# Set-up semaphores split per engine; post-attention residual double-buffered per batch and archived by the Pool engine into the input's storage

A Trainium2 kernel in raw Bass, reviewed for correctness before it was run.

## The reference

~~~python
import numpy as np
import jax
import jax.numpy as jnp
def _softmax(x, axis=-1):
    return jax.nn.softmax(x, axis=axis)
def _gelu(x):
    return jax.nn.gelu(x, approximate=True)
def _silu(x):
    return jax.nn.silu(x)
def _sigmoid(x):
    return jax.nn.sigmoid(x)
def _layernorm(x, axis=-1, eps=1e-05):
    m = jnp.mean(x, axis=axis, keepdims=True)
    v = jnp.var(x, axis=axis, keepdims=True)
    return (x - m) / jnp.sqrt(v + eps)
def _scatter_add(tgt, idx, src, axis=0):
    return tgt.at[idx].add(src)
def _segment_sum(src, seg, n):
    return jax.ops.segment_sum(src, seg, n)
kernel_name = 'mk_seq_preln_d1_jaxref_r8_72a439'
def setup_inputs(seed: int=0):
    np.random.seed(seed)
    _w = jnp.asarray
    def _L0_attn_setup():
        import jax, jax.numpy as jnp
        import numpy as np
        B, N, D = (4, 512, 128)
        H, F = (16, 128)
        HD = D // H
        key = jax.random.key(seed)
        k1, k2, k3, k4, k5 = jax.random.split(key, 5)
        x = jax.random.normal(k1, (B, N, D), dtype=jnp.float32)
        W_qkv = jax.random.normal(k2, (3 * D, D), dtype=jnp.float32) * np.sqrt(2.0 / D)
        proj = jax.random.normal(k3, (H, HD, F), dtype=jnp.float32) / np.sqrt(HD)
        W_out = jax.random.normal(k4, (D, D), dtype=jnp.float32) * np.sqrt(2.0 / D)
        b_out = jnp.zeros((D,), dtype=jnp.float32)
        return {'x': x, 'W_qkv': W_qkv, 'proj': proj, 'W_out': W_out, 'b_out': b_out}
    _L0_attn_in = _L0_attn_setup()
    def _L0_ffn_setup():
        import jax, jax.numpy as jnp
        import numpy as np
        EMBED_DIM = 128
        HIDDEN_DIM = 512
        NUM_EXPERTS = 8
        TOP_K = 2
        key = jax.random.key(seed)
        ks = jax.random.split(key, 4)
        std1 = float(np.sqrt(2.0 / EMBED_DIM))
        std2 = float(np.sqrt(2.0 / HIDDEN_DIM))
        x = jax.random.normal(ks[0], (1, 256, EMBED_DIM), dtype=jnp.float32)
        w_router = jax.random.normal(ks[1], (EMBED_DIM, NUM_EXPERTS), dtype=jnp.float32) * 0.02
        w1 = jax.random.normal(ks[2], (NUM_EXPERTS, EMBED_DIM, HIDDEN_DIM), dtype=jnp.float32) * std1
        b1 = jnp.zeros((NUM_EXPERTS, HIDDEN_DIM), dtype=jnp.float32)
        w2 = jax.random.normal(ks[3], (NUM_EXPERTS, HIDDEN_DIM, EMBED_DIM), dtype=jnp.float32) * std2
        b2 = jnp.zeros((NUM_EXPERTS, EMBED_DIM), dtype=jnp.float32)
        return {'x': x, 'w_router': w_router, 'w1': w1, 'b1': b1, 'w2': w2, 'b2': b2}
    _L0_ffn_in = _L0_ffn_setup()
    _d = {'L0_attn_x': _L0_attn_in['x'], 'L0_attn_W_qkv': _L0_attn_in['W_qkv'], 'L0_attn_proj': _L0_attn_in['proj'], 'L0_attn_W_out': _L0_attn_in['W_out'], 'L0_attn_b_out': _L0_attn_in['b_out'], 'L0_ffn_w_router': _L0_ffn_in['w_router'], 'L0_ffn_w1': _L0_ffn_in['w1'], 'L0_ffn_b1': _L0_ffn_in['b1'], 'L0_ffn_w2': _L0_ffn_in['w2'], 'L0_ffn_b2': _L0_ffn_in['b2']}
    _x0 = _d['L0_attn_x']
    _d['L0_attn_x'] = jax.random.normal(jax.random.fold_in(jax.random.key(seed), 1), (8, 256, 128), dtype=_x0.dtype)
    del _x0
    return _d
def reference(L0_attn_x, L0_attn_W_qkv, L0_attn_proj, L0_attn_W_out, L0_attn_b_out, L0_ffn_w_router, L0_ffn_w1, L0_ffn_b1, L0_ffn_w2, L0_ffn_b2):
    def _L0_attn_ref(x, W_qkv, proj, W_out, b_out):
        import jax, jax.numpy as jnp
        import numpy as np
        B, N, D = (4, 512, 128)
        H, F = (16, 128)
        HD = D // H
        b, n, d = x.shape
        qkv = x @ W_qkv.T
        q, k, v = jnp.split(qkv, 3, axis=-1)
        reshp = lambda t: t.reshape(b, n, H, HD).transpose(0, 2, 1, 3)
        q, k, v = (reshp(q), reshp(k), reshp(v))
        q_p = jax.nn.elu(jnp.einsum('bhnd,hdf->bhnf', q, proj)) + 1.0
        k_p = jax.nn.elu(jnp.einsum('bhnd,hdf->bhnf', k, proj)) + 1.0
        kv = jnp.einsum('bhnf,bhnd->bhfd', k_p, v)
        attn = jnp.einsum('bhnf,bhfd->bhnd', q_p, kv)
        k_sum = k_p.sum(axis=2)
        z = 1.0 / (jnp.einsum('bhnf,bhf->bhn', q_p, k_sum) + 1e-08)
        attn = attn * z[..., None]
        attn = attn.transpose(0, 2, 1, 3).reshape(b, n, d)
        return attn @ W_out.T + b_out
    def _L0_ffn_ref(x, w_router, w1, b1, w2, b2):
        import jax, jax.numpy as jnp
        import numpy as np
        EMBED_DIM = 128
        HIDDEN_DIM = 512
        NUM_EXPERTS = 8
        TOP_K = 2
        orig_shape = x.shape
        xf = x.reshape(-1, EMBED_DIM)
        logits = xf @ w_router
        probs = jax.nn.softmax(logits, axis=-1)
        topk_w, topk_idx = jax.lax.top_k(probs, TOP_K)
        mask = jax.nn.one_hot(topk_idx, NUM_EXPERTS, dtype=xf.dtype)
        weights = jnp.sum(topk_w[..., None] * mask, axis=1)
        h = jnp.einsum('te,ieh->tih', xf, w1) + b1
        h = jax.nn.gelu(h)
        out = jnp.einsum('tih,ihe->tie', h, w2) + b2
        out = jnp.sum(out * weights[..., None], axis=1)
        return out.reshape(orig_shape)
    x = L0_attn_x
    x = x + _L0_attn_ref(_layernorm(x, axis=-1), L0_attn_W_qkv, L0_attn_proj, L0_attn_W_out, L0_attn_b_out)
    x = x + _L0_ffn_ref(_layernorm(x, axis=-1), L0_ffn_w_router, L0_ffn_w1, L0_ffn_b1, L0_ffn_w2, L0_ffn_b2)
    return x
_drawn_inputs = setup_inputs
def setup_inputs(seed=0):
    import zlib
    import numpy as np
    out = dict(_drawn_inputs(seed))
    spreads = {'L0_attn_b_out': (0.0, 0.1), 'L0_ffn_b1': (0.0, 0.377), 'L0_ffn_b2': (0.0, 0.378)}
    factors = {}
    for name, (base, spread) in spreads.items():
        noise = np.random.default_rng([zlib.crc32(name.encode()), seed]).standard_normal(out[name].shape)
        drawn = base * np.exp(spread * noise) if base else spread * noise
        out[name] = jnp.asarray(drawn.astype(out[name].dtype))
    for name, factor in factors.items():
        out[name] = (out[name] * factor).astype(out[name].dtype)
    return out
~~~

## The kernel before

This version failed with a data race:

~~~text
RaceCondition: Single-core race (core 0)
WRITE(v_z) without proper synchronization with prior op WRITE(v_z) which is DVE instruction #51, but this WRITE is only synchronized with DVE instructions through #41.
Prior Instruction I-445 : DVE Memset out=[dt.float32@v_z_set:[[2048, 128], [1, 2048]]] mode=Const constant=0  update:S[set_up]++1
Current Instruction I-245 :  PL TensorCopy out=[dt.float32@v_z_set:[[2048, 128], [256, 4], [32, 4], [1, 8]]] in=[dt.float32@v_all_set:[[2048, 128], [64, 4], [1, 32]]]  update:S[vz_done]++1
~~~

~~~python
from contextlib import ExitStack
import concourse.bass as bass
from concourse import mybir
F32 = mybir.dt.float32
F32R = mybir.dt.float32r
U32 = mybir.dt.uint32
ALU = mybir.AluOpType
ACT = mybir.ActivationFunctionType
AX = mybir.AxisListType
P = 128
D = 128
B, N = 8, 256
T = B * N // P
TPB = N // P
H, HD, F = 16, 8, 128
G = 4
HG = H // G
KS = 97
U = 16
RING = 4
FR = 8
SLOT = 16
CH = 4
TC = T // CH
E, HID = 8, 512
C = HID // P
GT = 512
NG = T * P // GT
EPS = 1e-5
CONSTS = 7
def build(nc, x, wqkvT, proj3, woT, bout, wr, w1, b1, w2, b2, ident, expert_no, pick, out):
    with ExitStack() as ctx:
        def sb(name, shape, dt=F32):
            return ctx.enter_context(nc.sbuf_tensor(name, shape, dt))
        def ps(name, shape):
            return ctx.enter_context(nc.psum_tensor(name, shape, F32))
        def sem(name):
            return ctx.enter_context(nc.semaphore(name))
        ident_s = sb("ident_s", [P, P])
        wqkvT_s = sb("wqkvT_s", [D, 3 * D])
        woT_s = sb("woT_s", [D, D])
        bout_s = sb("bout_s", [P, D])
        ones_row = sb("ones_row", [1, P])
        proj_raw = sb("proj_raw", [96, H * F])
        proj_st = sb("proj_st", [KS, H * F], F32R)
        wr_s = sb("wr_s", [D, E])
        w1_s = sb("w1_s", [D, E, HID])
        w2_s = sb("w2_s", [P, E, C, D])
        b1_s = sb("b1_s", [P, E, C])
        b2_s = sb("b2_s", [E, D])
        expert_no_s = sb("expert_no_s", [P, E])
        pick_s = sb("pick_s", [E, E, P])
        half_neg = sb("half_neg", [P, TC])
        eps_col = sb("eps_col", [P, 1])
        x_all = sb("x_all", [P, T, D])
        xb = sb("xb", [P, T, D])
        xn = sb("xn", [P, 2, TC, D])
        stats = sb("stats", [P, T, 6])
        mv = sb("mv", [P, T, 2])
        rstd = sb("rstd", [P, T])
        xnT = sb("xnT", [D, 2, TC * P])
        qk_hi = sb("qk_hi", [D, 2, T * P], F32R)
        qk_lo = sb("qk_lo", [D, 2, T * P], F32R)
        v_all = sb("v_all", [P, T, D])
        v_z = sb("v_z", [P, 2, TPB, H, 2 * SLOT])
        stack = sb("stack", [KS, 2, G, 2, N], F32R)
        exps = sb("exps", [P, RING, 512])
        feats = sb("feats", [P, FR, 512])
        kvT = sb("kvT", [P, 2 * F])
        kv_z = sb("kv_z", [F, H, 2 * SLOT])
        atT = sb("atT", [P, 2 * N])
        rden = sb("rden", [P, TPB * H])
        attn = sb("attn", [P, TPB, D])
        attnT = sb("attnT", [D, N])
        stats2 = sb("stats2", [P, TPB, 6])
        mv2 = sb("mv2", [P, TPB, 2])
        rstd2 = sb("rstd2", [P, TPB])
        x1 = sb("x1", [P, T, D])
        xn2 = sb("xn2", [P, TPB, D])
        xn2T = sb("xn2T", [D, T * P])
        lmax = sb("lmax", [P, T])
        lexp = sb("lexp", [P, T, E])
        lsum = sb("lsum", [P, T])
        probs = sb("probs", [P, T, E])
        top8 = sb("top8", [P, T, 8])
        topi = sb("topi", [P, T, 8], U32)
        topf = sb("topf", [P, T, 2])
        chosen = sb("chosen", [P, 2, T, E])
        gate = sb("gate", [P, T, E])
        gateT = sb("gateT", [E, T * P])
        gel = exps
        gs = feats
        yT = atT
        res = sb("res", [P, GT // P, D])
        feat_ps = ps("feat_ps", [P, RING, 512])
        kv_ps = ps("kv_ps", [P, 512])
        at_ps = ps("at_ps", [P, 512])
        mix_ps = ps("mix_ps", [P, 512])
        x_ps = ps("x_ps", [P, 512])
        consts_in = sem("consts_in")
        projw_in = sem("projw_in")
        ffw_in = sem("ffw_in")
        x_in = [sem("x_in_first"), sem("x_in_rest")]
        set_up = sem("set_up")
        proj_split = sem("proj_split")
        ln_stats = sem("ln_stats")
        ln_mv = sem("ln_mv")
        ln_veps = sem("ln_veps")
        ln_rstd = sem("ln_rstd")
        ln_xn = sem("ln_xn")
        xb_done = sem("xb_done")
        xnT_ps = sem("xnT_ps")
        xnT_sb = sem("xnT_sb")
        qk_mm = sem("qk_mm")
        v_mm = sem("v_mm")
        hi_done = sem("hi_done")
        lo_done = sem("lo_done")
        v_done = sem("v_done")
        feat_mm = sem("feat_mm")
        exp_done = sem("exp_done")
        feat_done = sem("feat_done")
        feat_used = sem("feat_used")
        vz_done = sem("vz_done")
        kvT_sb = sem("kvT_sb")
        kvz_ps = sem("kvz_ps")
        kvz_sb = sem("kvz_sb")
        atT_sb = sem("atT_sb")
        atok_ps = sem("atok_ps")
        den_done = sem("den_done")
        rden_done = sem("rden_done")
        attn_done = sem("attn_done")
        attnT_ps = sem("attnT_ps")
        attnT_sb = sem("attnT_sb")
        y_mm = sem("y_mm")
        x1_done = sem("x1_done")
        l2_stats = sem("l2_stats")
        l2_mv = sem("l2_mv")
        l2_veps = sem("l2_veps")
        l2_rstd = sem("l2_rstd")
        l2_xn = sem("l2_xn")
        xn2T_ps = sem("xn2T_ps")
        xn2T_sb = sem("xn2T_sb")
        logit_mm = sem("logit_mm")
        route = sem("route")
        lexp_done = sem("lexp_done")
        gateT_ps = sem("gateT_ps")
        gateT_sb = sem("gateT_sb")
        hid_mm = sem("hid_mm")
        gelu_done = sem("gelu_done")
        wb_mm = sem("wb_mm")
        gs_done = sem("gs_done")
        ex_mm = sem("ex_mm")
        yT_sb = sem("yT_sb")
        back_ps = sem("back_ps")
        res_done = sem("res_done")
        stored = sem("stored")
        dve_met = sem("dve_met")
        pool_met = sem("pool_met")
        sp_met = sem("sp_met")
        stack_in = [sem("stack_in_even"), sem("stack_in_odd")]
        lg_all = mix_ps[:, 0:T * E].rearrange("p (t e) -> p t e", e=E)
        zeros_in = 3
        block = ctx.enter_context(nc.Block())
        @block.sync
        def _(sp):
            xt = x.rearrange("(t p) d -> p t d", p=P)
            sp.dma_start(x_all[:, 0:4, :], xt[:, 0:4, :]).then_inc(x_in[0], 16)
            sp.dma_start(x_all[:, 4:T, :], xt[:, 4:T, :]).then_inc(x_in[1], 16)
            sp.dma_start(ident_s[:], ident).then_inc(consts_in, 16)
            sp.dma_start(wqkvT_s[:], wqkvT).then_inc(consts_in, 16)
            sp.dma_start(woT_s[:], woT).then_inc(consts_in, 16)
            sp.dma_start(bout_s[:], bout).then_inc(consts_in, 16)
            sp.dma_start(proj_raw[:], proj3).then_inc(projw_in, 16)
            sp.dma_start(wr_s[:], wr).then_inc(consts_in, 16)
            sp.dma_start(expert_no_s[:], expert_no).then_inc(consts_in, 16)
            sp.dma_start(pick_s[:], pick).then_inc(consts_in, 16)
            sp.dma_start(w1_s[:], w1.rearrange("e d h -> d e h")).then_inc(ffw_in, 16)
            sp.dma_start(w2_s[:], w2.rearrange("e (c p) d -> p e c d", p=P)).then_inc(ffw_in, 16)
            sp.dma_start(b1_s[:], b1).then_inc(ffw_in, 16)
            sp.dma_start(b2_s[:], b2).then_inc(ffw_in, 16)
            hi_v = qk_hi[:].bitcast(F32).rearrange("p s (b n) -> p s b n", n=N)
            lo_v = qk_lo[:].bitcast(F32).rearrange("p s (b n) -> p s b n", n=N)
            st = stack[:].bitcast(F32)
            def stack_batch(b, k, hi_rows, lo_rows):
                for g in range(G):
                    rows = slice(32 * g, 32 * g + 32)
                    for at, src in ((0, hi_rows), (32, lo_rows), (64, hi_rows)):
                        sp.dma_start(st[at:at + 32, k, g, :, :], src[rows]).then_inc(stack_in[k], 16)
            sp.wait_ge(hi_done, 1)
            sp.wait_ge(lo_done, 1)
            for b in range(2):
                stack_batch(b, b, hi_v[:, :, b, :], lo_v[:, :, b, :])
            hi_k = qk_hi[:].bitcast(F32).rearrange("p s (i k n) -> p s i k n", n=N, k=2)
            lo_k = qk_lo[:].bitcast(F32).rearrange("p s (i k n) -> p s i k n", n=N, k=2)
            with sp.Fori(1, B // 2) as i:
                for k in range(2):
                    sp.wait_ge(feat_mm, i * (2 * U) + (k - 1) * U)
                    sp.sem_inc(sp_met)
                    sp.wait_ge(hi_done, i + 1)
                    sp.sem_inc(sp_met)
                    sp.wait_ge(lo_done, i + 1)
                    sp.sem_inc(sp_met)
                    stack_batch(i, k, hi_k[:, :, i, k, :], lo_k[:, :, i, k, :])
            ot = out.rearrange("(g t p) d -> g p t d", p=P, t=GT // P)
            for g in range(NG):
                sp.wait_ge(res_done, g + 1)
                sp.dma_start(ot[g], res[:]).then_inc(stored, 16)
                sp.wait_ge(stored, 16 * (g + 1))
        def batches(eng, body):
            body(0, 0, 0, True, False, False)
            body(1, 1, 0, True, True, False)
            with eng.Fori(0, B // 2 - 1) as i:
                body(i * 2 + 2, 0, i + 1, True, True, True)
                body(i * 2 + 3, 1, i + 1, True, True, True)
            body(B, 0, B // 2, False, True, True)
            body(B + 1, 1, B // 2, False, False, True)
        def is_first(b):
            return isinstance(b, int) and b == 0
        xb_v = xb[:].rearrange("p (b j) d -> p b (j d)", j=TPB)
        x1_v = x1[:].rearrange("p (b j) d -> p b (j d)", j=TPB)
        xn2T_v = xn2T[:].rearrange("p (b n) -> p b n", n=N)
        @block.gpsimd
        def _(pool):
            pool.memset(ones_row[:], 1.0).then_inc(set_up, 1)
            pool.memset(half_neg[:], -0.5).then_inc(set_up, 1)
            for c in range(CH):
                ts = slice(c * TC, (c + 1) * TC)
                pool.wait_ge(ln_mv, TC * (c + 1))
                pool.tensor_scalar(rstd[:, ts], mv[:, ts, 1], EPS, None, ALU.add).then_inc(ln_veps, 1)
                pool.wait_ge(ln_veps, c + 1)
                pool.wait_ge(set_up, zeros_in)
                pool.tensor_tensor(rstd[:, ts], rstd[:, ts], half_neg[:], ALU.pow).then_inc(ln_rstd, 1)
            pool.wait_ge(consts_in, 16 * CONSTS)
            pool.tensor_tensor(xb[:], x_all[:], bout_s[:].rearrange("p (o d) -> p o d", o=1).to_broadcast((P, T, D)),
                               ALU.add).then_inc(xb_done, 1)
            v_src = v_all[:].rearrange("p (b j) (s l h d) -> p b l (j s) h d", j=TPB, s=2, l=2, h=HG)
            def body(b, k, r, units, tail, norm):
                if units:
                    pool.wait_ge(v_done, r + 1)
                    pool.sem_inc(pool_met)
                    if not (isinstance(b, int) and b < 2):
                        pool.wait_ge(feat_used, b * U - (2 * U - 8))
                        pool.sem_inc(pool_met)
                    for l in range(2):
                        dst = v_z[:, k, :, :, :].rearrange("p j (s l h) c -> p l (j s) h c", s=2, l=2)
                        pool.tensor_copy(dst[:, l, :, :, SLOT * l:SLOT * l + HD], v_src[:, b, l]).then_inc(vz_done, 1)
                if norm:
                    xv = x1_v[:, b - 2, :].rearrange("p (j d) -> p j d", j=TPB)
                    pool.wait_ge(l2_mv, b * 2 - 2)
                    pool.sem_inc(pool_met)
                    pool.tensor_scalar(rstd2[:], mv2[:, :, 1], EPS, None, ALU.add).then_inc(l2_veps, 1)
                    pool.wait_ge(l2_veps, b - 1)
                    pool.tensor_tensor(rstd2[:], rstd2[:], half_neg[:, 0:TPB], ALU.pow).then_inc(l2_rstd, 1)
                    pool.wait_ge(l2_rstd, b - 1)
                    pool.sem_inc(pool_met)
                    for j in range(TPB):
                        pool.tensor_scalar(xn2[:, j, :], xv[:, j, :], mv2[:, j, 0:1], rstd2[:, j:j + 1],
                                           ALU.subtract, ALU.mult).then_inc(l2_xn, 1)
            batches(pool, body)
        @block.vector
        def _(dve):
            dve.memset(stack[96:97, :, :, :, :].bitcast(F32), 1.0).then_inc(set_up, 1)
            def stats_of(c):
                for t in range(c * TC, (c + 1) * TC):
                    dve.bn_stats(stats[:, t, :], x_all[:, t, :]).then_inc(ln_stats, 1)
                dve.wait_ge(ln_stats, (c + 1) * TC)
                for t in range(c * TC, (c + 1) * TC):
                    dve.bn_aggr(mv[:, t, :], stats[:, t, :]).then_inc(ln_mv, 1)
            def norm_of(c):
                dve.wait_ge(ln_rstd, c + 1)
                if c >= 2:
                    dve.wait_ge(xnT_ps, c - 1)
                for j in range(TC):
                    t = c * TC + j
                    dve.tensor_scalar(xn[:, c % 2, j, :], x_all[:, t, :], mv[:, t, 0:1], rstd[:, t:t + 1],
                                      ALU.subtract, ALU.mult).then_inc(ln_xn, 1)
            def lo_of(c):
                dve.wait_ge(hi_done, c + 1)
                cs = slice(c * TC * P, (c + 1) * TC * P)
                dve.tensor_tensor(qk_lo[:, :, cs], feat_ps[:, 2 * (c % 2):2 * (c % 2) + 2, :],
                                  qk_hi[:, :, cs].bitcast(F32), ALU.subtract).then_inc(lo_done, 1)
            dve.wait_ge(x_in[0], 16)
            stats_of(0)
            dve.wait_ge(x_in[1], 16)
            stats_of(1)
            norm_of(0)
            stats_of(2)
            norm_of(1)
            stats_of(3)
            norm_of(2)
            lo_of(0)
            norm_of(3)
            dve.memset(v_z[:], 0.0).then_inc(set_up, 1)
            dve.memset(kv_z[:], 0.0).then_inc(set_up, 1)
            dve.memset(proj_st[96:97, :].bitcast(F32), 1.0).then_inc(set_up, 1)
            dve.wait_ge(projw_in, 16)
            dve.tensor_copy(proj_st[0:96, :], proj_raw[:]).then_inc(proj_split, 1)
            dve.wait_ge(proj_split, 1)
            dve.tensor_tensor(proj_st[64:96, :], proj_raw[64:96, :], proj_st[64:96, :].bitcast(F32),
                              ALU.subtract).then_inc(proj_split, 1)
            dve.wait_ge(set_up, 5)
            for l in range(2):
                ones_at = v_z[:].rearrange("p k j (s l h) c -> p l (k j s) h c", s=2, l=2)
                dve.memset(ones_at[:, l, :, :, SLOT * l + HD], 1.0).then_inc(set_up, 1)
            for c in range(1, CH):
                lo_of(c)
            by_head = mix_ps[:].rearrange("p (t c) -> p t c", c=SLOT)
            def body(b, k, r, units, tail, norm):
                for u in range(U):
                    if units:
                        dve.wait_ge(exp_done, b * U + (u + 1))
                        if not (isinstance(b, int) and b * U + u < FR):
                            dve.wait_ge(feat_used, b * U + (u + 1 - FR))
                        dve.scalar_tensor_tensor(out=feats[:, u % FR, :], in0=exps[:, u % RING, :], scalar=1.0,
                                                 in1=feat_ps[:, u % RING, :], op0=ALU.min, op1=ALU.max
                                                 ).then_inc(feat_done, 1)
                    if norm and u == 0:
                        dve.wait_ge(x1_done, b - 1)
                        dve.sem_inc(dve_met)
                        xv = x1_v[:, b - 2, :].rearrange("p (j d) -> p j d", j=TPB)
                        for j in range(TPB):
                            dve.bn_stats(stats2[:, j, :], xv[:, j, :]).then_inc(l2_stats, 1)
                    if norm and u == 1:
                        dve.wait_ge(l2_stats, b * 2 - 2)
                        dve.sem_inc(dve_met)
                        for j in range(TPB):
                            dve.bn_aggr(mv2[:, j, :], stats2[:, j, :]).then_inc(l2_mv, 1)
                    if tail and u == 6:
                        dve.wait_ge(atok_ps, b)
                        dve.tensor_scalar(rden[:], by_head[:, :, HD], 1e-8, None, ALU.add).then_inc(den_done, 1)
                        dve.wait_ge(den_done, b)
                        dve.reciprocal(rden[:], rden[:]).then_inc(rden_done, 1)
                        dve.wait_ge(rden_done, b)
                        dve.tensor_tensor(attn[:].rearrange("p j (h d) -> p (j h) d", d=HD), by_head[:, :, 0:HD],
                                          rden[:].rearrange("p (t o) -> p t o", o=1).to_broadcast((P, TPB * H, HD)),
                                          ALU.mult).then_inc(attn_done, 1)
                    if tail and u == 12:
                        dve.wait_ge(y_mm, b)
                        dve.tensor_tensor(x1_v[:, b - 1, :], mix_ps[:, 0:TPB * D], xb_v[:, b - 1, :],
                                          ALU.add).then_inc(x1_done, 1)
            dve.wait_ge(xb_done, 1)
            batches(dve, body)
            dve.wait_ge(logit_mm, T)
            step = 0
            def link(ins):
                nonlocal step
                step += 1
                ins.then_inc(route, 1)
                dve.wait_ge(route, step)
            link(dve.tensor_reduce(lmax[:], lg_all, AX.X, ALU.max))
            bc = lambda t: t.rearrange("p (t o) -> p t o", o=1).to_broadcast((P, T, E))
            link(dve.tensor_tensor(lexp[:], lg_all, bc(lmax[:]), ALU.subtract))
            dve.wait_ge(lexp_done, 1)
            link(dve.tensor_reduce(lsum[:], lexp[:], AX.X, ALU.add))
            link(dve.reciprocal(lsum[:], lsum[:]))
            link(dve.tensor_tensor(probs[:], lexp[:], bc(lsum[:]), ALU.mult))
            for t in range(T):
                ins = dve.max(top8[:, t, :], probs[:, t, :])
            link(ins)
            for t in range(T):
                ins = dve.max_index(topi[:, t, :], top8[:, t, :], probs[:, t, :])
            link(ins)
            link(dve.tensor_copy(topf[:], topi[:, :, 0:2]))
            en = expert_no_s[:].rearrange("p (o e) -> p o e", o=1).to_broadcast((P, T, E))
            for r in range(2):
                link(dve.tensor_tensor(chosen[:, r, :, :], en,
                                       topf[:, :, r:r + 1].to_broadcast((P, T, E)), ALU.is_equal))
            link(dve.tensor_tensor(chosen[:, 0, :, :], chosen[:, 0, :, :], chosen[:, 1, :, :], ALU.add))
            link(dve.tensor_tensor(gate[:], probs[:], chosen[:, 0, :, :], ALU.mult))
            dve.wait_ge(ffw_in, 64)
            for g in range(NG):
                n = g * E
                for e in range(E):
                    for c in range(C):
                        m = (n + e) * C + c
                        dve.wait_ge(gelu_done, m + 1)
                        dve.wait_ge(wb_mm, n + e + 1)
                        if m >= 4:
                            dve.wait_ge(ex_mm, m - 3)
                        dve.tensor_tensor(gs[:, c, :], gel[:, c, :], at_ps[:], ALU.mult).then_inc(gs_done, 1)
                dve.wait_ge(back_ps, g + 1)
                if g:
                    dve.wait_ge(stored, 16 * g)
                dve.tensor_tensor(res[:].rearrange("p t d -> p (t d)"), kv_ps[:],
                                  x1[:, 4 * g:4 * g + 4, :].rearrange("p t d -> p (t d)"),
                                  ALU.add).then_inc(res_done, 1)
        @block.scalar
        def _(act):
            def xnT_of(c):
                act.wait_ge(xnT_ps, c + 1)
                if c >= 2:
                    act.wait_ge(v_mm, c - 1)
                act.copy(xnT[:, c % 2, :], x_ps[:]).then_inc(xnT_sb, 1)
            def hi_of(c):
                act.wait_ge(qk_mm, c + 1)
                act.copy(qk_hi[:, :, c * TC * P:(c + 1) * TC * P],
                         feat_ps[:, 2 * (c % 2):2 * (c % 2) + 2, :]).then_inc(hi_done, 1)
            def v_of(c):
                act.wait_ge(v_mm, c + 1)
                act.copy(v_all[:, c * TC:(c + 1) * TC, :],
                         mix_ps[:].rearrange("p (t d) -> p t d", d=D)).then_inc(v_done, 1)
            xnT_of(0)
            for c in range(CH):
                hi_of(c)
                if c + 1 < CH:
                    xnT_of(c + 1)
                v_of(c)
            def body(b, k, r, units, tail, norm):
                for u in range(U):
                    if units:
                        act.wait_ge(feat_mm, b * U + (u + 1))
                        act.activation(exps[:, u % RING, :], feat_ps[:, u % RING, :], ACT.Exp,
                                       bias=-1.0).then_inc(exp_done, 1)
                    if tail and u == 5:
                        act.wait_ge(feat_used, b * U)
                        act.copy(atT[:], at_ps[:]).then_inc(atT_sb, 1)
                    if norm and u == 9:
                        act.wait_ge(xn2T_ps, b - 1)
                        act.copy(xn2T_v[:, b - 2, :], at_ps[:, N:2 * N]).then_inc(xn2T_sb, 1)
                    if units and u == 12:
                        act.wait_ge(feat_used, b * U + 8)
                        act.copy(kvT[:], kv_ps[:, 0:2 * F]).then_inc(kvT_sb, 1)
                    if tail and u == 12:
                        act.wait_ge(attnT_ps, b)
                        act.copy(attnT[:], at_ps[:, 0:N]).then_inc(attnT_sb, 1)
                    if units and u == 14:
                        act.wait_ge(kvz_ps, b + 1)
                        src = kv_ps[:, 2 * F:4 * F].rearrange("p (s h l c) -> p l s h c", s=2, h=HG, l=2)
                        dst = kv_z[:].rearrange("p (s l h) c -> p l s h c", s=2, l=2)
                        for l in range(2):
                            cp = act.copy(dst[:, l, :, :, SLOT * l:SLOT * l + SLOT], src[:, l])
                        cp.then_inc(kvz_sb, 1)
            act.wait_ge(set_up, 7)
            batches(act, body)
            act.wait_ge(route, 2)
            act.activation(lexp[:], lexp[:], ACT.Exp).then_inc(lexp_done, 1)
            act.wait_ge(ffw_in, 64)
            for g in range(NG):
                act.wait_ge(gateT_ps, g + 1)
                act.copy(gateT[:, g * GT:(g + 1) * GT], x_ps[0:E, :]
                         ).then_inc(gateT_sb, 1)
            for g in range(NG):
                for e in range(E):
                    for c in range(C):
                        m = (g * E + e) * C + c
                        act.wait_ge(hid_mm, m + 1)
                        if m >= 4:
                            act.wait_ge(gs_done, m - 3)
                        act.activation(gel[:, c, :], feat_ps[:, c, :], ACT.Gelu_apprx_tanh,
                                       bias=b1_s[:, e, c:c + 1]).then_inc(gelu_done, 1)
                act.wait_ge(ex_mm, (g + 1) * E * C)
                act.copy(yT[:], mix_ps[:]).then_inc(yT_sb, 1)
        @block.tensor
        def _(pe):
            pe.wait_ge(consts_in, 16 * CONSTS)
            def xnT_of(c):
                pe.wait_ge(ln_xn, TC * (c + 1))
                if c:
                    pe.wait_ge(xnT_sb, c)
                for j in range(TC):
                    mm = pe.transpose(x_ps[:, j * P:(j + 1) * P], xn[:, c % 2, j, :], ident_s[:])
                mm.then_inc(xnT_ps, 1)
            def qk_of(c):
                pe.wait_ge(xnT_sb, c + 1)
                if c >= 2:
                    pe.wait_ge(lo_done, c - 1)
                for s in range(2):
                    mm = pe.matmul(feat_ps[:, 2 * (c % 2) + s, :], wqkvT_s[:, s * D:(s + 1) * D], xnT[:, c % 2, :],
                                   start=True, stop=True)
                mm.then_inc(qk_mm, 1)
            def v_of(c):
                if c:
                    pe.wait_ge(v_done, c)
                for j in range(TC):
                    mm = pe.matmul(mix_ps[:, j * D:(j + 1) * D], xnT[:, c % 2, j * P:(j + 1) * P],
                                   wqkvT_s[:, 2 * D:3 * D], start=True, stop=True)
                mm.then_inc(v_mm, 1)
            xnT_of(0)
            for c in range(CH):
                qk_of(c)
                if c + 1 < CH:
                    xnT_of(c + 1)
                v_of(c)
            pe.wait_ge(proj_split, 2)
            pe.wait_ge(set_up, 7)
            pe.wait_ge(lo_done, CH)
            pe.wait_ge(v_done, CH)
            def feature(k, u):
                bank = u % RING
                if u < 8:
                    g, j = u // 2, u % 2
                    mm = pe.matmul(feat_ps[:, bank, :], stack[:, k, g, 1, j * P:(j + 1) * P],
                                   proj_st[:, g * 512:(g + 1) * 512], start=True, stop=True)
                else:
                    for h in (2 * (u - 8), 2 * (u - 8) + 1):
                        mm = pe.matmul(feat_ps[:, bank, (h % 2) * N:(h % 2 + 1) * N],
                                       proj_st[:, h * F:(h + 1) * F], stack[:, k, h // HG, 0, :],
                                       start=True, stop=True)
                mm.then_inc(feat_mm, 1)
            def kv_round(k, u):
                g, j = u // 2, u % 2
                for h in range(HG):
                    mm = pe.matmul(kv_ps[32 * h:32 * h + 32, (g // 2) * F:(g // 2 + 1) * F],
                                   v_z[:, k, j, HG * g + h, :], feats[:, u, h * F:(h + 1) * F],
                                   start=(g % 2 == 0 and j == 0), stop=(g % 2 == 1 and j == 1))
                mm.then_inc(feat_used, 1)
            def attn_round(g):
                for h in range(HG):
                    mm = pe.matmul(at_ps[32 * h:32 * h + 32, (g // 2) * N:(g // 2 + 1) * N],
                                   kv_z[:, HG * g + h, :], feats[:, 2 * g + h // 2, (h % 2) * N:(h % 2 + 1) * N],
                                   start=(g % 2 == 0), stop=(g % 2 == 1))
                mm.then_inc(feat_used, 2)
            def body(b, k, r, units, tail, norm):
                if units:
                    pe.wait_ge(stack_in[k], r * (12 * 16) + 12 * 16)
                for u in range(U):
                    if units:
                        if not (isinstance(b, int) and b * U + u < RING):
                            pe.wait_ge(feat_done, b * U + (u + 1 - RING))
                        feature(k, u)
                    if tail and u in (1, 2, 4):
                        if not units and u == 1:
                            pe.wait_ge(feat_done, b * U)
                        attn_round((1, 2, 2, 3)[u - 1])
                    if units and u == 4:
                        pe.wait_ge(vz_done, b * 2 + 2)
                    if units and 4 <= u < 12:
                        kv_round(k, u - 4)
                    if tail and u == 7:
                        pe.wait_ge(atT_sb, b)
                        if norm:
                            pe.wait_ge(x1_done, b - 1)
                        for j in range(TPB):
                            for s in range(2):
                                mm = pe.transpose(mix_ps[:, (2 * j + s) * P:(2 * j + s + 1) * P],
                                                  atT[:, s * N + j * P:s * N + (j + 1) * P], ident_s[:])
                        mm.then_inc(atok_ps, 1)
                    if norm and u == 8:
                        pe.wait_ge(l2_xn, b * 2 - 2)
                        for j in range(TPB):
                            mm = pe.transpose(at_ps[:, N + j * P:N + (j + 1) * P], xn2[:, j, :], ident_s[:])
                        mm.then_inc(xn2T_ps, 1)
                    if tail and u == 11:
                        pe.wait_ge(attn_done, b)
                        if norm:
                            pe.wait_ge(xn2T_sb, b - 1)
                        for j in range(TPB):
                            mm = pe.transpose(at_ps[:, j * P:(j + 1) * P], attn[:, j, :], ident_s[:])
                        mm.then_inc(attnT_ps, 1)
                    if units and u == 13:
                        pe.wait_ge(kvT_sb, b + 1)
                        for s in range(2):
                            mm = pe.transpose(kv_ps[:, (2 + s) * F:(3 + s) * F], kvT[:, s * F:(s + 1) * F], ident_s[:])
                        mm.then_inc(kvz_ps, 1)
                    if tail and u == 14:
                        pe.wait_ge(attnT_sb, b)
                        for j in range(TPB):
                            mm = pe.matmul(mix_ps[:, j * D:(j + 1) * D], attnT[:, j * P:(j + 1) * P], woT_s[:],
                                           start=True, stop=True)
                        mm.then_inc(y_mm, 1)
                    if units and u == 15:
                        pe.wait_ge(kvz_sb, b + 1)
                        attn_round(0)
            batches(pe, body)
            pe.wait_ge(xn2T_sb, B)
            for t in range(T):
                mm = pe.matmul(mix_ps[:, t * E:(t + 1) * E], xn2T[:, t * P:(t + 1) * P], wr_s[:], start=True, stop=True)
                mm.then_inc(logit_mm, 1)
            pe.wait_ge(route, 12)
            for g in range(NG):
                if g:
                    pe.wait_ge(gateT_sb, g)
                for t in range(4):
                    mm = pe.transpose(x_ps[0:E, t * P:(t + 1) * P], gate[:, 4 * g + t, :], ident_s[:])
                mm.then_inc(gateT_ps, 1)
            pe.wait_ge(gateT_sb, NG)
            pe.wait_ge(ffw_in, 64)
            def up(m):
                g, e, c = m // (E * C), m // C % E, m % C
                if m >= 4:
                    pe.wait_ge(gelu_done, m - 3)
                pe.matmul(feat_ps[:, c, :], w1_s[:, e, c * P:(c + 1) * P], xn2T[:, g * GT:(g + 1) * GT],
                          start=True, stop=True).then_inc(hid_mm, 1)
            def down(m):
                g, e, c = m // (E * C), m // C % E, m % C
                if m % (E * C) == 0:
                    if g:
                        pe.wait_ge(yT_sb, g)
                    pe.matmul(mix_ps[:], b2_s[:], gateT[:, g * GT:(g + 1) * GT], start=True, stop=False)
                if c == 0:
                    if m:
                        pe.wait_ge(gs_done, m)
                    pe.matmul(at_ps[:], pick_s[:, e, :], gateT[:, g * GT:(g + 1) * GT], start=True,
                              stop=True).then_inc(wb_mm, 1)
                pe.wait_ge(gs_done, m + 1)
                pe.matmul(mix_ps[:], w2_s[:, e, c, :], gs[:, c, :], start=False,
                          stop=(m % (E * C) == E * C - 1)).then_inc(ex_mm, 1)
            M = NG * E * C
            for m in range(M + 4):
                if m < M:
                    up(m)
                if m >= 4:
                    down(m - 4)
                    if (m - 3) % (E * C) == 0:
                        g = (m - 3) // (E * C) - 1
                        pe.wait_ge(yT_sb, g + 1)
                        if g:
                            pe.wait_ge(res_done, g)
                        for t in range(4):
                            mm = pe.transpose(kv_ps[:, t * P:(t + 1) * P], yT[:, t * P:(t + 1) * P], ident_s[:])
                        mm.then_inc(back_ps, 1)
_OUT = (B, N, D)
def kernel(L0_attn_x, L0_attn_W_qkv, L0_attn_proj, L0_attn_W_out, L0_attn_b_out, L0_ffn_w_router,
           L0_ffn_w1, L0_ffn_b1, L0_ffn_w2, L0_ffn_b2):
    import numpy as np
    import concourse.bacc as bacc
    from concourse.bass_utils import run_bass_kernel_spmd
    proj = np.asarray(L0_attn_proj)
    proj3 = np.zeros((3, HG, HD, G, HG, F), proj.dtype)
    for j in range(HG):
        proj3[:, j, :, :, j, :] = proj.reshape(G, HG, HD, F)[:, j].transpose(1, 0, 2)
    pick = np.zeros((E, E, P), np.float32)
    for e in range(E):
        pick[e, e, :] = 1.0
    arrays = {
        "x": np.asarray(L0_attn_x).reshape(T * P, D),
        "wqkvT": np.asarray(L0_attn_W_qkv).T,
        "proj3": proj3.reshape(96, H * F),
        "woT": np.asarray(L0_attn_W_out).T.reshape(2, 2, HG, HD, D).transpose(0, 2, 1, 3, 4).reshape(D, D),
        "bout": np.tile(np.asarray(L0_attn_b_out).reshape(1, D), (P, 1)),
        "wr": np.asarray(L0_ffn_w_router),
        "w1": np.asarray(L0_ffn_w1),
        "b1": np.asarray(L0_ffn_b1).reshape(E, C, P).transpose(2, 0, 1),
        "w2": np.asarray(L0_ffn_w2),
        "b2": np.asarray(L0_ffn_b2),
        "ident": np.eye(P, dtype=np.float32),
        "expert_no": np.tile(np.arange(E, dtype=np.float32), (P, 1)),
        "pick": pick,
    }
    arrays = {k: np.ascontiguousarray(v) for k, v in arrays.items()}
    nc = bacc.Bacc("TRN2", target_bir_lowering=False, num_devices=1)
    args = [nc.dram_tensor(k, v.shape, mybir.dt.from_np(v.dtype), kind="ExternalInput").ap() for k, v in arrays.items()]
    out = nc.dram_tensor("out", (T * P, D), F32, kind="ExternalOutput").ap()
    build(nc, *args, out)
    r = run_bass_kernel_spmd(nc, [arrays], core_ids=[0])
    return r.results[0]["out"].reshape(B, N, D)
~~~

## The change

Each engine that fills constants now counts them on its own semaphore, so a wait names exactly the fills it depends on. The Pool engine also waits for all six Vector fills before it writes values into `v_z`. The attention residual of one batch goes into a two-slot `x1_cur`, which the second layer norm reads at static addresses. Pool copies each batch into the storage of `x_all`, which is dead by then, and `x1_kept` releases that copy to the final residual add.

~~~diff
--- before.py
+++ after.py
@@ -74,9 +74,10 @@
         attnT = sb("attnT", [D, N])
         stats2 = sb("stats2", [P, TPB, 6])
         mv2 = sb("mv2", [P, TPB, 2])
         rstd2 = sb("rstd2", [P, TPB])
-        x1 = sb("x1", [P, T, D])
+        x1_cur = sb("x1_cur", [P, 2, TPB, D])
+        x1 = x_all
         xn2 = sb("xn2", [P, TPB, D])
         xn2T = sb("xn2T", [D, T * P])
         lmax = sb("lmax", [P, T])
         lexp = sb("lexp", [P, T, E])
@@ -100,9 +101,9 @@
         consts_in = sem("consts_in")
         projw_in = sem("projw_in")
         ffw_in = sem("ffw_in")
         x_in = [sem("x_in_first"), sem("x_in_rest")]
-        set_up = sem("set_up")
+        pool_set, dve_set = sem("pool_set"), sem("dve_set")
         proj_split = sem("proj_split")
         ln_stats = sem("ln_stats")
         ln_mv = sem("ln_mv")
         ln_veps = sem("ln_veps")
@@ -132,8 +133,9 @@
         attnT_ps = sem("attnT_ps")
         attnT_sb = sem("attnT_sb")
         y_mm = sem("y_mm")
         x1_done = sem("x1_done")
+        x1_kept = sem("x1_kept")
         l2_stats = sem("l2_stats")
         l2_mv = sem("l2_mv")
         l2_veps = sem("l2_veps")
         l2_rstd = sem("l2_rstd")
@@ -158,9 +160,8 @@
         pool_met = sem("pool_met")
         sp_met = sem("sp_met")
         stack_in = [sem("stack_in_even"), sem("stack_in_odd")]
         lg_all = mix_ps[:, 0:T * E].rearrange("p (t e) -> p t e", e=E)
-        zeros_in = 3
         block = ctx.enter_context(nc.Block())
         @block.sync
         def _(sp):
             xt = x.rearrange("(t p) d -> p t d", p=P)
@@ -220,16 +221,16 @@
         x1_v = x1[:].rearrange("p (b j) d -> p b (j d)", j=TPB)
         xn2T_v = xn2T[:].rearrange("p (b n) -> p b n", n=N)
         @block.gpsimd
         def _(pool):
-            pool.memset(ones_row[:], 1.0).then_inc(set_up, 1)
-            pool.memset(half_neg[:], -0.5).then_inc(set_up, 1)
+            pool.memset(ones_row[:], 1.0).then_inc(pool_set, 1)
+            pool.memset(half_neg[:], -0.5).then_inc(pool_set, 1)
             for c in range(CH):
                 ts = slice(c * TC, (c + 1) * TC)
                 pool.wait_ge(ln_mv, TC * (c + 1))
                 pool.tensor_scalar(rstd[:, ts], mv[:, ts, 1], EPS, None, ALU.add).then_inc(ln_veps, 1)
                 pool.wait_ge(ln_veps, c + 1)
-                pool.wait_ge(set_up, zeros_in)
+                pool.wait_ge(pool_set, 2)
                 pool.tensor_tensor(rstd[:, ts], rstd[:, ts], half_neg[:], ALU.pow).then_inc(ln_rstd, 1)
             pool.wait_ge(consts_in, 16 * CONSTS)
             pool.tensor_tensor(xb[:], x_all[:], bout_s[:].rearrange("p (o d) -> p o d", o=1).to_broadcast((P, T, D)),
                                ALU.add).then_inc(xb_done, 1)
@@ -244,23 +245,26 @@
                     for l in range(2):
                         dst = v_z[:, k, :, :, :].rearrange("p j (s l h) c -> p l (j s) h c", s=2, l=2)
                         pool.tensor_copy(dst[:, l, :, :, SLOT * l:SLOT * l + HD], v_src[:, b, l]).then_inc(vz_done, 1)
                 if norm:
-                    xv = x1_v[:, b - 2, :].rearrange("p (j d) -> p j d", j=TPB)
+                    pool.wait_ge(x1_done, b - 1)
+                    pool.sem_inc(pool_met)
+                    pool.tensor_copy(x1_v[:, b - 2, :], x1_cur[:, k].rearrange("p j d -> p (j d)")).then_inc(x1_kept, 1)
                     pool.wait_ge(l2_mv, b * 2 - 2)
                     pool.sem_inc(pool_met)
                     pool.tensor_scalar(rstd2[:], mv2[:, :, 1], EPS, None, ALU.add).then_inc(l2_veps, 1)
                     pool.wait_ge(l2_veps, b - 1)
                     pool.tensor_tensor(rstd2[:], rstd2[:], half_neg[:, 0:TPB], ALU.pow).then_inc(l2_rstd, 1)
                     pool.wait_ge(l2_rstd, b - 1)
                     pool.sem_inc(pool_met)
                     for j in range(TPB):
-                        pool.tensor_scalar(xn2[:, j, :], xv[:, j, :], mv2[:, j, 0:1], rstd2[:, j:j + 1],
+                        pool.tensor_scalar(xn2[:, j, :], x1_cur[:, k, j, :], mv2[:, j, 0:1], rstd2[:, j:j + 1],
                                            ALU.subtract, ALU.mult).then_inc(l2_xn, 1)
+            pool.wait_ge(dve_set, 6)
             batches(pool, body)
         @block.vector
         def _(dve):
-            dve.memset(stack[96:97, :, :, :, :].bitcast(F32), 1.0).then_inc(set_up, 1)
+            dve.memset(stack[96:97, :, :, :, :].bitcast(F32), 1.0).then_inc(dve_set, 1)
             def stats_of(c):
                 for t in range(c * TC, (c + 1) * TC):
                     dve.bn_stats(stats[:, t, :], x_all[:, t, :]).then_inc(ln_stats, 1)
                 dve.wait_ge(ln_stats, (c + 1) * TC)
@@ -289,20 +293,20 @@
             stats_of(3)
             norm_of(2)
             lo_of(0)
             norm_of(3)
-            dve.memset(v_z[:], 0.0).then_inc(set_up, 1)
-            dve.memset(kv_z[:], 0.0).then_inc(set_up, 1)
-            dve.memset(proj_st[96:97, :].bitcast(F32), 1.0).then_inc(set_up, 1)
+            dve.memset(v_z[:], 0.0).then_inc(dve_set, 1)
+            dve.memset(kv_z[:], 0.0).then_inc(dve_set, 1)
+            dve.memset(proj_st[96:97, :].bitcast(F32), 1.0).then_inc(dve_set, 1)
             dve.wait_ge(projw_in, 16)
             dve.tensor_copy(proj_st[0:96, :], proj_raw[:]).then_inc(proj_split, 1)
             dve.wait_ge(proj_split, 1)
             dve.tensor_tensor(proj_st[64:96, :], proj_raw[64:96, :], proj_st[64:96, :].bitcast(F32),
                               ALU.subtract).then_inc(proj_split, 1)
-            dve.wait_ge(set_up, 5)
+            dve.wait_ge(dve_set, 2)
             for l in range(2):
                 ones_at = v_z[:].rearrange("p k j (s l h) c -> p l (k j s) h c", s=2, l=2)
-                dve.memset(ones_at[:, l, :, :, SLOT * l + HD], 1.0).then_inc(set_up, 1)
+                dve.memset(ones_at[:, l, :, :, SLOT * l + HD], 1.0).then_inc(dve_set, 1)
             for c in range(1, CH):
                 lo_of(c)
             by_head = mix_ps[:].rearrange("p (t c) -> p t c", c=SLOT)
             def body(b, k, r, units, tail, norm):
@@ -316,11 +320,10 @@
                                                  ).then_inc(feat_done, 1)
                     if norm and u == 0:
                         dve.wait_ge(x1_done, b - 1)
                         dve.sem_inc(dve_met)
-                        xv = x1_v[:, b - 2, :].rearrange("p (j d) -> p j d", j=TPB)
                         for j in range(TPB):
-                            dve.bn_stats(stats2[:, j, :], xv[:, j, :]).then_inc(l2_stats, 1)
+                            dve.bn_stats(stats2[:, j, :], x1_cur[:, k, j, :]).then_inc(l2_stats, 1)
                     if norm and u == 1:
                         dve.wait_ge(l2_stats, b * 2 - 2)
                         dve.sem_inc(dve_met)
                         for j in range(TPB):
@@ -335,9 +338,9 @@
                                           rden[:].rearrange("p (t o) -> p t o", o=1).to_broadcast((P, TPB * H, HD)),
                                           ALU.mult).then_inc(attn_done, 1)
                     if tail and u == 12:
                         dve.wait_ge(y_mm, b)
-                        dve.tensor_tensor(x1_v[:, b - 1, :], mix_ps[:, 0:TPB * D], xb_v[:, b - 1, :],
+                        dve.tensor_tensor(x1_cur[:, 1 - k].rearrange("p j d -> p (j d)"), mix_ps[:, 0:TPB * D], xb_v[:, b - 1, :],
                                           ALU.add).then_inc(x1_done, 1)
             dve.wait_ge(xb_done, 1)
             batches(dve, body)
             dve.wait_ge(logit_mm, T)
@@ -367,8 +370,9 @@
                                        topf[:, :, r:r + 1].to_broadcast((P, T, E)), ALU.is_equal))
             link(dve.tensor_tensor(chosen[:, 0, :, :], chosen[:, 0, :, :], chosen[:, 1, :, :], ALU.add))
             link(dve.tensor_tensor(gate[:], probs[:], chosen[:, 0, :, :], ALU.mult))
             dve.wait_ge(ffw_in, 64)
+            dve.wait_ge(x1_kept, B)
             for g in range(NG):
                 n = g * E
                 for e in range(E):
                     for c in range(C):
@@ -429,9 +433,9 @@
                         dst = kv_z[:].rearrange("p (s l h) c -> p l s h c", s=2, l=2)
                         for l in range(2):
                             cp = act.copy(dst[:, l, :, :, SLOT * l:SLOT * l + SLOT], src[:, l])
                         cp.then_inc(kvz_sb, 1)
-            act.wait_ge(set_up, 7)
+            act.wait_ge(dve_set, 6)
             batches(act, body)
             act.wait_ge(route, 2)
             act.activation(lexp[:], lexp[:], ACT.Exp).then_inc(lexp_done, 1)
             act.wait_ge(ffw_in, 64)
@@ -481,9 +485,9 @@
                 if c + 1 < CH:
                     xnT_of(c + 1)
                 v_of(c)
             pe.wait_ge(proj_split, 2)
-            pe.wait_ge(set_up, 7)
+            pe.wait_ge(dve_set, 6)
             pe.wait_ge(lo_done, CH)
             pe.wait_ge(v_done, CH)
             def feature(k, u):
                 bank = u % RING
~~~

## The check

The check is the build for the chip, then a run in the instruction-level simulator with its race detector on. The run must end, and the outputs must be finite and agree with the reference within bounds. The ways it can end:

A. it passes
B. a data race: two accesses to the same memory (SBUF, PSUM or DRAM) that nothing orders, a PSUM bank conflict among them
C. a semaphore race: a wait that different increments can meet, or an increment or clear that is not ordered with a wait and can change what the wait sees
D. deadlock or hang: instructions wait on each other for ever, whether the build finds the cycle, the simulator stops, or the run times out
E. NaN or inf turns up in an output or on the way
F. wrong values: finite, but they differ from the reference by more than the check allows
G. a read of memory that was never written or still holds another tile's data, or an access out of bounds
H. the build refuses the kernel: no space, an operand or instruction that the hardware rules do not allow, or a check of the builder such as low-precision accumulation
I. the chip stops the program with an error

## The review, before the run

**Set-up counts.** `dve_set` receives six increments, all from Vector: `stack` row 96, `v_z`, `kv_z`, `proj_st` row 96, and two strips of ones. `dve.wait_ge(dve_set, 2)` therefore covers the `v_z` memset before the ones go in. Pool, Scalar and Tensor all wait for 6. Pool's wait stands before `batches(pool, body)`, which closes the reported write-write race. `pool_set` reaches 2 from Pool alone, so `half_neg` is ready before `pow`. No semaphore has mixed producers, and no use of `set_up` or `zeros_in` remains.

No cycle arises at this wait. Vector needs `ln_rstd` 4, `hi_done` 1 and `projw_in` first, and Pool supplies its part before it waits.

**`x1_cur` slots.** Body b writes batch b-1 into slot 1-k and reads batch b-2 from slot k. With k = b%2 the parities agree in the static bodies 0, 1, 8, 9 and in the loop's 2 to 7.

The write in body b replaces batch b-3, which Pool read in body b-1. Vector first passes `dve.wait_ge(y_mm, b)`. Tensor reaches that only after `l2_xn` 2b-2 at u=8 and `xn2T_sb` b-1 at u=11. Pool's body b norm, and so its earlier copy and reads, is then complete. Vector's own `bn_stats` is covered by `l2_stats`.

**`x1 = x_all`.** The old readers are `bn_stats`, `norm_of` and Pool's `xb` add. All precede any `x1_done`, because Vector waits `xb_done` before its batches. Pool waits `x1_done` b-1 before each copy. Bodies 2 to 9 give eight `x1_kept` increments, matching `dve.wait_ge(x1_kept, B)` before the final reads. Even if a dynamic address is taken as the whole tensor, successive copies are ordered through `l2_xn`, `y_mm` and `x1_done`.

**`feat_used`.** On entering body b it stands at 16b-6. Attention rounds bring it to 16b-4, 16b-2 and 16b, and key/value rounds to 16b+8. Vector's 16b+u-7 and Pool's 16b-24 each name the right last reader, and Scalar's 16b and 16b+8 the right last writer.

**Deadlock.** Vector waits `y_mm` at its u=12 while Tensor issues it at u=14. Tensor then needs `feat_done` 16b+11, and Vector has already given 16b+13. `attnT_sb` and `kvT_sb` come from Scalar's u=12, which needs only Tensor's u=12. The wait at Vector's u=6 on Tensor's u=7 also clears.

**PSUM.**
- `at_ps` passes from attention to `xn2T` to `attnT`, each after the previous Scalar copy.
- `mix_ps` is guarded by `x1_done` and `attn_done`.
- `kv_ps` is guarded by `kvT_sb` and `kvz_sb`.
- The accumulating groups start per 32-partition quadrant. The Trainium skill's "PSUM — Partial Sum Buffer" says a start clears written-bits only in the bank and quadrants written, so the four `h` groups are independent and the `s` groups follow one another.

**Stack loads.** Each batch adds 12×16 = 192, and Tensor waits r·192+192. A refill waits `feat_mm` 32i-16 or 32i, after the last reader of that slot.

**MoE tail.** There are twelve `link` steps against `route` 12. `gs`, `gel`, `at_ps`, `yT` and `res` are protected by `ex_mm`, `gs_done`, `yT_sb`, `res_done` and `stored`.

**Space and shapes.** SBUF is about 205.5 KB per partition, some 6 KB less than before, against about 213 KB usable. `x1_cur[:, k]` flattens to 256 columns, matching `x1_v[:, b - 2, :]`.

**Numerics.** The high/low split gives hi·hi + lo·hi + hi·lo plus 1. max(min(exp,1), x+1) equals elu+1. The head order (s h l d) matches the permuted `woT`. Top-2 gates are not renormalised, as in the reference.

**Least trust.** The slot reuse of `x1_cur` has no direct wait from Vector on Pool. It rests on the long chain through `l2_xn`, `xn2T_sb` and `y_mm`. The previous run also stopped at the first `v_z` copy, so later code was not exercised there.

Chances: A 0.78, B 0.09, C 0.02, D 0.03, E 0.01, F 0.04, G 0.01, H 0.02, I 0.00.

Forecast: A

## The result

The version passed the check.

## Why

**The old race.** The earlier run names both sides: the Vector memset of all of `v_z`, #51, and the Pool copy into `v_z`. It says Pool was ordered only after Vector instructions through #41. Counting Vector's engine instructions gives 1 for `stack`, 8 for each `stats_of` and 4 for each `norm_of`. #41 is then the last `bn_aggr` of `stats_of(3)`, which Pool awaits through `ln_mv`. #51 is `dve.memset(v_z[:], 0.0)`, which follows `norm_of(2)`, `lo_of(0)` and `norm_of(3)`.

The old `pool.wait_ge(set_up, zeros_in)` asked for 3. Pool's own two memsets and the `stack` memset already made 3, so it never covered the zeros in `v_z`.

**The repair.** `dve_set` is raised only by Vector, six times, and `pool.wait_ge(dve_set, 6)` stands before `batches(pool, body)`. A total of 6 cannot be met without the `v_z` memset and both strips of ones.

Position matters as well. In code order Vector's `dve.wait_ge(ln_rstd, c + 1)` in `norm_of(0)` precedes the `v_z` memset, and Pool's `ln_rstd` increments precede Pool's new wait. Had the new wait been put above the `rstd` loop, Vector would wait for `ln_rstd` and Pool for `dve_set`, for ever (not run).

**`x1_cur`.** Body b writes batch b-1 into slot 1-k and reads batch b-2 from slot k, with k = b%2 throughout. Writing slot k instead would make body 2 read slot 0 before any write (not run).

For reuse, Vector passes `dve.wait_ge(y_mm, b)` before it writes. Tensor issues `y_mm` at u=14, after `pe.wait_ge(l2_xn, b * 2 - 2)` at u=8. That count is Pool's last norm instruction of body b, which follows the `x1_kept` copy in Pool's queue. So every read of batch b-2 is over before the write, and the older batch b-3 in the overwritten slot is safer still.

**`x1 = x_all`.** All early readers of `x_all` come before Vector's batches: its own statistics and norms in its queue, and the `xb` add through `dve.wait_ge(xb_done, 1)`. Pool's copy waits `pool.wait_ge(x1_done, b - 1)`, which can rise only after that.

Bodies 2 to 9 each give one `x1_kept`, eight in all, and `dve.wait_ge(x1_kept, B)` asks for 8. A wait for 9 would hang (not run).

**`v_z` reuse.** Pool's `feat_used` wait is 16b-24. Each batch contributes eight key/value increments and four attention increments of 2. On entering body b, for b from 1 to 8, the count is 16b-6, and the key/value rounds of body b-2 end at 16(b-2)+8 = 16b-24.

**Space.** `x1_cur` takes 2048 bytes per partition where `x1` took 8192. The total is 205,532 bytes against about 208 KiB.

**Not settled.** The semaphore split and the `x1_cur` rework arrived together, and the message concerns only `v_z`. No run shows whether the old `x1` would have failed later, or whether the split alone would have passed. The margin of the numbers is not printed.

## On a chip

A simulator pass does not show the engines' real timing or the exact `Exp`, `Gelu_apprx_tanh` and Pool `ALU.pow` results on silicon. The Trainium skill's "PSUM — Partial Sum Buffer" says two engines in one bank and quadrant collide even on disjoint columns or when both only read. Nothing shown says whether the race detector models every such pairing, so the code's waits around `feat_ps`, `at_ps`, `kv_ps`, `mix_ps` and `x_ps` carry that burden.

## The review in hindsight

The forecast was right. The deciding step was to recount `dve_set` by producer, "six increments, all from Vector", and to place Pool's wait before its batches while checking that Vector's six fills need nothing that Pool issues after that wait. That closes the reported race and the deadlock the new wait might have brought.

The place it trusted least, slot reuse in `x1_cur`, holds with more room than it says. It argued from batch b-3, but the same chain through `l2_xn` and `y_mm` already orders the write after all reads of batch b-2, so even a single slot would be ordered. The chain is long, yet every link is a queue order or a wait that the review quotes or names.

One thing it left unsaid is why the old wait failed: 3 was met by two Pool memsets and the `stack` memset. That count, with Pool's wait on `ln_mv`, explains why Pool was ordered through #41 and not #51, and it would have made the repair's sufficiency plainer.

## What to carry to other kernels

When several engines raise one semaphore, list which increments can meet each wait; a count can be reached without the one write that matters, as the old wait for 3 was. With a counter per compute engine, check that the awaited value cannot be reached without the needed write; DMAs in flight together that share a counter can complete out of order, so a partial count of them does not name which transfer has landed. After adding a wait, check in code order that everything its producer needs from the waiting engine is issued before the wait. When storage is reused, follow the chain from the last reader to the new writer and match every increment count over all bodies, static and looped.
